# A change to a kernel

A Trainium2 kernel in raw Bass. Each change is traced through the code before it is run; then its result is given, and at the end why.

## The inputs

From the reference program:

~~~python
kernel_name = 'mk_decoder_postln_d1_seqx_r4_ef8fb2'
~~~

The reference program's inputs, by name, type and shape:

~~~text
x: float32 [16, 256, 256]
ctx_1024: float32 [16, 77, 256]
L0_attn_in_w: float32 [512, 256]
L0_attn_in_b: float32 [512]
L0_attn_conv_w: float32 [512, 1, 4]
L0_attn_conv_b: float32 [512]
L0_attn_xp_w: float32 [32, 512]
L0_attn_xp_b: float32 [32]
L0_attn_out_w: float32 [256, 16]
L0_attn_out_b: float32 [256]
L0_xattn_gamma_media: float32 [256]
L0_xattn_beta_media: float32 [256]
L0_xattn_gamma_lat: float32 [256]
L0_xattn_beta_lat: float32 [256]
L0_xattn_Wq: float32 [256, 1024]
L0_xattn_bq: float32 [1024]
L0_xattn_Wkv: float32 [256, 2048]
L0_xattn_bkv: float32 [2048]
L0_xattn_Wo: float32 [1024, 256]
L0_xattn_bo: float32 [256]
L0_ffn_expert_embeddings: float32 [8, 256]
L0_ffn_first_linear: float32 [8, 512, 256]
L0_ffn_second_linear: float32 [8, 256, 512]
~~~

## The kernel

This version passes the check below. Parts that the changes do not touch are left out, as marked.

~~~python
from contextlib import ExitStack
import concourse.bass as bass
from concourse import mybir
ACT = mybir.ActivationFunctionType
ALU = mybir.AluOpType
AX = mybir.AxisListType
F32 = mybir.dt.float32
F32R = mybir.dt.float32r
BF16 = mybir.dt.bfloat16
U32 = mybir.dt.uint32
H = 8
E = 8
NC = 77
NK = 333
NP = 334
ROW = 272
EPS = 1e-5
FAR = 65536.0
C_INB, C_CB, C_CW, C_XPB, C_BQ, C_BKV, C_GM, C_BM, C_GL, C_BL, C_E = 0, 4, 8, 24, 25, 33, 49, 51, 53, 55, 57
C_END = 73
K_ID, K_TRI, K_IOTA, K_BASE, K_TOK, K_DUMP = 0, 128, 256, 272, 288, 290
K_END = 294
RANK = dict(Q=-1.3, K=-1.3, q=-1.2, k=-1.2, V=-1.0, Vc=-1.0, v=-1.0, vc=-1.0, S=-0.6, m=-0.5, x=-0.5, r=-0.4,
            T0=0.0, T1=0.0, pt0=0.0, pt1=0.0, PV=0.3, o=0.3, W=0.6, s1=-4.0, s1x=8.0, rt=8.0, rtx=2.0,
            wt=0.0, wv=0.0, ws=0.0, wg=0.0, gs=1, kvl=1, xl=1, pc=1, fT=-0.55)
class Program:
    LAG = {"tensor": dict(tensor=200, scalar=197, vector=196, gpsimd=200, sync=100),
           "scalar": dict(tensor=300, scalar=150, vector=152, gpsimd=175, sync=100),
           "vector": dict(tensor=256, scalar=128, vector=127, gpsimd=155, sync=100),
           "gpsimd": dict(tensor=200, scalar=110, vector=58, gpsimd=88, sync=100),
           "sync": dict(tensor=100, scalar=100, vector=100, gpsimd=100, sync=100)}
    WAIT = dict(tensor=RANK["wt"], vector=RANK["wv"], scalar=RANK["ws"], gpsimd=RANK["wg"], sync=0.0)
    def __init__(self, nc, sem):
        self.nc = nc
        self.sem = sem
        self.ops = {}
        self.turns = {}
    def op(self, engine, name, waits, cost, rank, issue):
        assert name not in self.ops, name
        self.ops[name] = dict(engine=engine, name=name, waits=list(waits), cost=cost, rank=rank,
                              issue=issue, slot=None, late=0.0, move=0.0)
    def dma(self, engine, name, waits, slot, rank, issue, cost=470.0, kb=256):
        self.op(engine, name, waits, cost, rank, issue)
        self.ops[name].update(slot=slot, late=1900.0, move=kb * 1024 / 350.0)
    def order(self):
        for o in self.ops.values():
            o["waits"] = [w for w in o["waits"] if w is not None]
            for w in o["waits"]:
                assert w in self.ops, (o["name"], w)
        left = {n: len(set(o["waits"])) for n, o in self.ops.items()}
        after = {}
        for n, o in self.ops.items():
            for w in set(o["waits"]):
                after.setdefault(w, []).append(n)
        ready, end, moved = {}, {}, 0.0
        engines = sorted({o["engine"] for o in self.ops.values()})
        cand = {g: [] for g in engines}
        free = {g: 0.0 for g in engines}
        queue = {g: [] for g in engines}
        for n, o in self.ops.items():
            if not left[n]:
                ready[n] = 0.0
                cand[o["engine"]].append(n)
        todo = len(self.ops)
        while todo:
            best = None
            for g in engines:
                if cand[g]:
                    s = max(free[g], min(ready[n] for n in cand[g]))
                    if best is None or s < best[0]:
                        best = (s, g)
            assert best is not None, [n for n in left if left[n]][:20]
            s, g = best
            near = s + self.WAIT[g]
            n = min((n for n in cand[g] if ready[n] <= near), key=lambda n: (self.ops[n]["rank"], ready[n]))
            s = max(s, ready[n])
            cand[g].remove(n)
            o = self.ops[n]
# ... lines 79 to 85 left out
            for m in after.get(n, ()):
                left[m] -= 1
                if not left[m]:
                    ready[m] = max(end[w] + self.LAG[self.ops[w]["engine"]][self.ops[m]["engine"]]
                                   for w in self.ops[m]["waits"])
                    cand[self.ops[m]["engine"]].append(m)
        self.planned = max(end.values())
        self.endt = end
        return queue
    def emit(self):
        queue = self.order()
        wanted = {w for o in self.ops.values() for w in o["waits"]}
        count, mark = {}, {}
        for g, ops in queue.items():
# ... lines 100 to 107 left out
        def run(g):
            def body(eng):
                seen = {}
                for o in queue.get(g, ()):
                    need = {}
                    for w in o["waits"]:
                        s, v = mark[w]
                        need[s] = max(v, need.get(s, 0))
                    for s, v in need.items():
                        if seen.get(s, 0) < v:
                            eng.wait_ge(sems[s], v)
                            seen[s] = v
                    last = o["issue"](eng)
                    if o["name"] in mark:
                        last.then_inc(sems[mark[o["name"]][0]], 16 if o["slot"] else 1)
            return body
        with self.nc.Block() as block:
            block.sync(run("sync"))
            block.tensor(run("tensor"))
            block.scalar(run("scalar"))
            block.vector(run("vector"))
            block.gpsimd(run("gpsimd"))
def decoder_layer(nc, x, xT, ctx_in, cols, consts, in_w, xp_w, out_w, Wq, Wkv, Wo, bo, w1, w2, out):
    NT = x.shape[0]
    RK = RANK
    NB = NT // 256
    CAP = NT // E
    CT = CAP // 128
    NI = NB * H
    SCALE = 128.0 ** -0.5
    xs = nc.dram_tensor("xs", [NT, ROW], F32, kind="Internal").ap()
    acc = nc.dram_tensor("acc", [NT + CAP, 256], F32, kind="Internal").ap()
    es = ExitStack()
    with es:
        sem = lambda name: es.enter_context(nc.semaphore(name))
        P = Program(nc, sem)
        op, dma = P.op, P.dma
        class Arena:
            def __init__(self, name, size, dt):
                self.t = es.enter_context(nc.sbuf_tensor(name, [128, size], dt))
                self.size, self.at = size, 0
# ... lines 149 to 162 left out
        R = Arena("R", 37200, F32R)
        F = Arena("F", 14700, F32)
        WQ = [R.take(2, 1024) for _ in range(2)]
        r_wkv = R.at
        WKV = [R.take(2, 2048) for _ in range(2)]
        r_wo = R.at
        WO = [R.take(8, 256) for _ in range(2)]
        r_s1 = R.at
        INW = [R.take(2, 512) for _ in range(2)]
        XPW = [R.take(4, 80) for _ in range(2)]
        OW = R.take(256)
        XS = [R.take(2, 256) for _ in range(2)]
        GS = [R.take(4, 256) for _ in range(2)]
        YS = R.take(256)
        XT2 = [R.take(2, 256) for _ in range(2)]
        ES = R.take(2, 40)
        KV = [[R.take(2, NP) for _ in range(2)] for _ in range(2)]
        QS = [[R.take(256) for _ in range(2)] for _ in range(3)]
        KS = [[R.take(NP) for _ in range(2)] for _ in range(3)]
        VS = [[R.take(3, 256) for _ in range(2)] for _ in range(2)]
        PTS = [[R.take(768) for _ in range(2)] for _ in range(2)]
        OS = [[R.take(256) for _ in range(2)] for _ in range(2)]
        FW1 = [[R.take(2, 512, at=b + 1024 * k) for k in range(2)] for b in (r_s1, r_wkv)]
        FW2 = [[R.take(4, 256, at=b + 2048 + 1024 * k) for k in range(2)] for b in (r_s1, r_wkv)]
        FX = [[R.take(2, CAP, at=r_wkv + 4096 + 2048 * s + 2 * CAP * k) for k in range(2)] for s in range(2)]
        FI = [[R.take(4, CAP, at=b + 4 * CAP * k) for k in range(2)] for b in (0, r_wo)]
        CO = F.take(C_END)
        KO = F.take(K_END)
        BQS = F.take(H)
        HXB = F.take(1)
        MH = F.take(4)
        RUN = F.take(E)
        BO = F.take(256)
        f_s1 = F.at
        XTR = [F.take(2, 256) for _ in range(2)]
        XR = [F.take(2, 256) for _ in range(2)]
        HP = F.take(4, 259)
        Z = F.take(4, 256)
        ZP = F.take(256)
        TH = F.take(4, 256)
        A, TB, ZB, YF = [F.take(256) for _ in range(4)]
# ... lines 204 to 206 left out
        LT = F.take(2, 256)
        CR = F.take(256)
        CZ = F.take(256)
        CTX = F.take(2, NC)
# ... lines 211 to 213 left out
        PM = [F.take(2, NP) for _ in range(2)]
# ... lines 215 to 217 left out
        LGT = F.take(256)
        LG = F.take(2, 8)
        M8 = F.take(2, 8)
        IF = F.take(2, 2)
        DW = F.take(2, 4)
        GT = F.take(2)
        OH = F.take(2, 2, 8)
        V8 = F.take(2, 8)
        G8 = F.take(2, 8)
        PR = F.take(2, 2, 8)
        SL = F.take(2, 2)
        NM = F.take(2, 2)
        RS = F.take(2, 2)
# ... lines 231 to 234 left out
        STG = [F.take(1024, at=k) for k in (f_pm, f_x1b, f_z1)]
        INIT = F.take(CT, ROW, at=f_y2 - 4 * ROW)
        INIT_ALL = F.take(4 * ROW, at=f_y2 - 4 * ROW)
        XSL = [F.take(CT, ROW, at=f_s1 + 5400 + CT * ROW * s) for s in range(2)]
        YO = [F.take(CT, 256, at=f_s1 + 5400 + 2 * 1088 + CT * 256 * s) for s in range(2)]
        RW1 = [F.take(2, 512, at=f_s1 + 2048 * s) for s in range(2)]
        RW2 = [F.take(4, 256, at=f_s1 + 2048 * s + 1024) for s in range(2)]
        NCH = NT // 256
        AC = [F.take(2, 256, at=f_s1 + 512 * s) for s in range(NCH)]
        assert f_s1 + 5400 + 2 * 1088 + 2 * 1024 <= f_y2 and f_s1 + 512 * NCH <= f_y2
        I8 = es.enter_context(nc.sbuf_tensor("I8", [128, 2, 8], U32))
        IX = es.enter_context(nc.sbuf_tensor("IX", [128, 2, 4], U32))
        IE = es.enter_context(nc.sbuf_tensor("IE", [128, 2, 4], U32))
        TRI = es.enter_context(nc.sbuf_tensor("TRI", [128, 128], BF16))
        ONE = es.enter_context(nc.sbuf_tensor("ONE", [128, 128], BF16))
        OHB = es.enter_context(nc.sbuf_tensor("OHB", [128, 2, 8], BF16))
        PS = es.enter_context(nc.psum_tensor("PS", [128, 8 * 512], F32))
        bank = lambda k: PS[:, 512 * k:512 * (k + 1)]
        SA = [bank(0), bank(1)]
        PT = PS[:, 1024:1024 + 768]
        PO = PS[:, 1024 + 768:2048]
        PW = bank(4)
        D0, D1, D2 = bank(5), bank(6), bank(7)
        ident = KO[:, K_ID:K_ID + 128]
        pre = lambda i, name, *a: name.format(*a) if i >= 0 else None
        tc = lambda n: 65 + 1.04 * n
        ac = lambda n: 94 + 0.833 * n
        pc = lambda n: 150 + 2.1 * n
        def hi_lo(tag, raw, hi, lo, n, waits, rank, scale=1.0, free=(), lo_on="vector", rows=slice(0, 128)):
            op("scalar", tag + ".h", [*waits, *free], ac(n), rank,
               lambda e: e.activation(hi, raw, ACT.Copy, scale=scale))
            if lo_on == "gpsimd":
                op("gpsimd", tag + ".l", [tag + ".h", *waits, *free], pc(n), rank,
                   lambda e: e.tensor_tensor(lo, raw, hi.bitcast(F32), ALU.subtract))
                return
            op("vector", tag + ".l", [tag + ".h", *waits, *free], tc(n), rank,
               lambda e: e.scalar_tensor_tensor(lo, raw, scale, hi.bitcast(F32), ALU.mult, ALU.subtract))
        def split3(e, dst, w, xr, first, last):
            for n, (i, j) in enumerate(((0, 0), (0, 1), (1, 0))):
                r = e.matmul(dst, w[i], xr[j], start=first and n == 0, stop=last and n == 2,
                             skip_group_check=True)
            return r
# ... lines 277 to 296 left out
        for tag, src, view, W, scale, a, rank, n, lo_on in raw_in:
# ... lines 298 to 305 left out
        STG_FREE = ["wv1.l", "wo1.l"]
        XPR = F.take(4, 32, at=f_y2)
        OWR = F.take(256, at=f_y2 + 128)
# ... lines 309 to 332 left out
        XPW_OK = ["xpw0.l", "xpw1.l", "xpw.s0", "xpw.s1"]
        OW_OK = ["ow0", "ow1", "ow.l", "ys.z"]
        op("gpsimd", "es.z", [], 100, -40, lambda e: e.memset(ES.bitcast(F32), 0.0))
        CE = CO[:, C_E:C_E + 16].rearrange("p (a b) -> p a b", a=2)
# ... lines 337 to 355 left out
        INIT_OK = "init.acc"
        def norm(tag, kind, src, dst, waits, rank, free=(), again=(), rows=128, tiles=2,
                 on=("vector", "scalar")):
            st, mv, rs, nr = stats[kind]
            r = slice(0, rows)
            ag = list(again)
            for t in range(tiles):
                op("vector", f"{tag}.s{t}", [*waits, *ag], 345, rank,
                   lambda e, t=t: e.bn_stats(st[r, t, :], src(t)))
                op("vector", f"{tag}.m{t}", [f"{tag}.s{t}", *ag], 80, rank,
# ... lines 366 to 385 left out
        def d2(name, ends):
            d2_end[name] = ends
# ... lines 388 to 400 left out
        def d2_turn(name):
            k = d2_place.get(name, 0)
            return ("turn", d2_order[k - 1]) if k else None
        def stage1(b):
# ... lines 405 to 420 left out
            for j in range(2):
                def mm(e, j=j):
                    for m in (2 * j, 2 * j + 1):
                        for c in range(2):
                            w = [INW[k][:, c, 128 * m:128 * m + 128] for k in range(2)]
                            r = split3(e, B_in[j][:, 256 * (m % 2):256 * (m % 2) + 256], w,
                                       [XS[k][:, c, :] for k in range(2)], m % 2 == 0 and c == 0, c == 1)
                    return r
                op("tensor", f"in{b}.{j}", [f"xl{b}.l", f"inw{j}.l", d2_turn(f"in{b}.{j}")], 1320, rk(0.1 + 0.1 * j), mm)
                d2(f"in{b}.{j}", [f"hp{b}.{2 * j}", f"hp{b}.{2 * j + 1}"])
                for m in (2 * j, 2 * j + 1):
# ... lines 432 to 439 left out
                    for k in range(1, 4):
# ... lines 441 to 448 left out
                        op("vector", f"z{b}.{m}.{k}", [f"z{b}.{m}.{k - 1}"], 396, rk(0.2),
                           lambda e, m=m, k=k, cw=cw: e.scalar_tensor_tensor(
                               Z[:, m, :], HP[:, m, 3 - k:259 - k], cw(3 - k), Z[:, m, :], ALU.mult, ALU.add))
            for k, (m0, m1) in enumerate(parts):
                n, ms = 256 * (m1 - m0), slice(m0, m1)
                op("scalar", f"th{b}.{k}", [f"z{b}.{m}.3" for m in range(m0, m1)] + [f"gs{p}.{j}.l" for j in (range(2) if b == 1 else range(1 if b else 0))], ac(n),
# ... lines 455 to 460 left out
            def xp(e):
                for m in range(4):
                    r = split3(e, B_xp[0:80, 0:256], [XPW[k][:, m, :] for k in range(2)],
                               [GS[k][:, m, :] for k in range(2)], m == 0, m == 3)
                return r
            op("tensor", f"xp{b}", [*[f"gs{b}.{k}.l" for k in range(len(parts))], *XPW_OK, d2_turn(f"xp{b}")], 1320, rk(0.5), xp)
            d2(f"xp{b}", [f"ea{b}", f"tb{b}", f"zb{b}", f"bb{b}"])
            op("scalar", f"ea{b}", [f"xp{b}", pre(p, "scan{}", p)], 420, rk(0.5),
# ... lines 469 to 486 left out
            def mo(e):
                for t in range(2):
                    r = e.matmul(B_out[:, 256 * t:256 * t + 256], YS[0:96, 128 * t:128 * t + 128], OW[0:96, :],
                                 start=t == 0, stop=True, skip_group_check=True)
                return r
            op("tensor", f"out{b}", [f"ys{b}.l", f"yh{b}.2", *OW_OK, d2_turn(f"out{b}")], 220, rk(0.6), mo)
            d2(f"out{b}", [f"y1{b}"])
            op("vector", f"y1{b}", [f"out{b}", f"ld.x{b}", *([f"n1{p}.{k}" for k in ("x0", "x1", "z0", "z1")] if b else [])], 600, rk(0.6),
               lambda e: e.tensor_tensor(Y1.rearrange("p t n -> p (t n)"), B_out,
                                         XR[s].rearrange("p t n -> p (t n)"), ALU.add))
            st, mv, rs, nr = stats["a"]
            again = [f"n1{p}.{k}" for k in ("x0", "x1", "z0", "z1")] if b else []
            for t in range(2):
                op("vector", f"n1{b}.s{t}", [f"y1{b}", *again], 335, rk(0.65),
# ... lines 501 to 510 left out
            op("vector", f"n1{b}.n", [f"n1{b}.r", *again], 80, rk(0.65),
               lambda e: e.scalar_tensor_tensor(nr.rearrange("p (a b) -> p a b", a=2),
                                                mv[:, :, 0].unsqueeze(1).to_broadcast([128, 2, 2]), -1.0,
                                                rs.rearrange("p (a b) -> p a b", a=2), ALU.mult, ALU.mult))
            for k, dst, on in (("z", Z1, ("vector", "scalar")), ("x", X1B[b % 3], ("scalar", "scalar"))):
                old = [pre(p, "zT{}", p), "wk0.l"] if k == "z" else [pre(b - 3, "y2{}", b - 3), *STG_FREE]
                f = rk(0.68) if k == "z" else rk(0.8)
                for t in range(2):
                    c = t if k == "x" else 2 + t
                    if on[t] == "scalar":
                        op("scalar", f"n1{b}.{k}{t}", [f"n1{b}.n", *old], 409, f,
                           lambda e, t=t, c=c, dst=dst: e.activation(dst[:, t, :], Y1[:, t, :], ACT.Identity,
                                                                     bias=nr[:, c:c + 1], scale=rs[:, c:c + 1]))
                        continue
                    op("vector", f"n1{b}.{k}{t}", [f"n1{b}.r", *old], 323, f,
                       lambda e, t=t, c=c, dst=dst: e.tensor_scalar(dst[:, t, :], Y1[:, t, :], mv[:, t, 0:1],
                                                                    rs[:, c:c + 1], ALU.subtract, ALU.mult))
            n2 = [f"n1{b}.z0", f"n1{b}.z1"]
            X1 = X1B[b % 3]
            op("gpsimd", f"x1b{b}", [f"n1{b}.x0", f"n1{b}.x1", "ld.bo"], 1230, rk(0.8),
               lambda e: e.tensor_tensor(X1, X1, BO.unsqueeze(1).to_broadcast([128, 2, 256]), ALU.add))
            def zt(e):
                for c in range(2):
                    for t in range(2):
                        r = e.transpose(B_z[:, 256 * c + 128 * t:256 * c + 128 * t + 128],
                                        Z1[:, t, 128 * c:128 * c + 128], ident)
                return r
            op("tensor", f"zT{b}", [*n2, "ld.consts", d2_turn(f"zT{b}")], 450, rk(0.75), zt)
            d2(f"zT{b}", [f"lt{b}.0", f"lt{b}.1"])
            for c in range(2):
                op("vector", f"lt{b}.{c}", [f"zT{b}", "ld.cols", "wk0.l", pre(p, "kv{}.l", p)], 455, rk(0.75),
                   lambda e, c=c: e.tensor_scalar(LT[:, c, :], B_z[:, 256 * c:256 * c + 256],
                                                  CO[:, C_GL + c:C_GL + c + 1], CO[:, C_BL + c:C_BL + c + 1],
                                                  ALU.mult, ALU.add))
            q = 8 * (b - 2) + 7
            old = [pre(b - 2, w, q) for w in ("Q{}", "K{}")] + [pre(b - 2, w, q // 2) for w in ("V{}", "Vc{}")]
            hi_lo(f"kv{b}", LT, KV[s][0][:, :, 0:256], KV[s][1][:, :, 0:256], 512,
                  [f"lt{b}.0", f"lt{b}.1"], rk(0.8), free=old, lo_on=aside("kvl"))
            dma("sync", f"ld.c{b}", [pre(p, "nc{}.a0", p)], "ld.c", early(-95, -64.8),
                lambda e: e.dma_start(CR[0:NC, :], ctx_in[b]), kb=77)
            n3 = norm(f"nc{b}", "c", lambda t: CR[0:NC, :], lambda t: CZ[0:NC, :], [f"ld.c{b}"], rk(0),
                      free=[pre(p, "cT{}", p)], again=[pre(p, "nc{}.a0", p)], rows=NC, tiles=1)
            def ct(e):
                for c in range(2):
                    r = e.transpose(B_c[:, NC * c:NC * c + NC], CZ[0:NC, 128 * c:128 * c + 128],
                                    KO[0:NC, K_ID:K_ID + NC])
                return r
            op("tensor", f"cT{b}", [*n3, "ld.consts", d2_turn(f"cT{b}")], 130, rk(0), ct)
            d2(f"cT{b}", [f"ct{b}.0", f"ct{b}.1"])
            for c in range(2):
                op("vector", f"ct{b}.{c}", [f"cT{b}", "ld.cols", pre(p, "kc{}.l", p)], 270, rk(0),
                   lambda e, c=c: e.tensor_scalar(CTX[:, c, :], B_c[:, NC * c:NC * c + NC],
                                                  CO[:, C_GM + c:C_GM + c + 1], CO[:, C_BM + c:C_BM + c + 1],
                                                  ALU.mult, ALU.add))
            hi_lo(f"kc{b}", CTX, KV[s][0][:, :, 256:NK], KV[s][1][:, :, 256:NK], 154,
                  [f"ct{b}.0", f"ct{b}.1"], rk(0.1), free=old)
        def head(b, h):
            i = 8 * b + h
            s, s2, half = b % 2, i % 2, h // 4
            kv = KV[s]
            Qb, Kb, Pb, Ob = QS[i % 3], KS[i % 3], PM[s2], OS[s2]
            pr = i // 2
            Vb = VS[pr % 2]
            ready = [f"kv{b}.l", f"kv.z0{s}", f"kv.z1{s}"]
            def proj(e, W, off, dst, n):
                for c in range(2):
                    r = split3(e, dst[:, 0:n], [W[k][:, c, off:off + 128] for k in range(2)],
                               [kv[k][:, c, 0:n] for k in range(2)], c == 0, c == 1)
                return r
            first = i % 2 == 0
            begin = (lambda *names: names) if i == 0 else (lambda *names: ())
            op("tensor", f"Q{i}", [*ready, f"wq{half}.l", pre(i - 1, "q{}.l", i - 1) if first else f"vl{pr}"],
               660, i + RK["Q"], lambda e: proj(e, WQ, 128 * h, D0, 256))
            op("scalar", f"q{i}.h", [f"Q{i}", "bqs", pre(i - 3, "S{}.1", i - 3)], 358, i + RK["q"],
               lambda e: e.activation(Qb[0], D0[:, 0:256], ACT.Identity, bias=BQS[:, h:h + 1]))
            op("vector", f"q{i}.l", [f"q{i}.h"], 400, i + RK["q"],
               lambda e: e.scalar_tensor_tensor(Qb[1], D0[:, 0:256], BQS[:, h:h + 1], Qb[0].bitcast(F32),
                                                ALU.add, ALU.subtract))
            op("tensor", f"K{i}", [*ready, *begin("lt0.0", "lt0.1"), f"kc{b}.l", f"wk{half}.l",
                                   pre(i - 1, "k{}.l", i - 1) if first else f"vcl{pr}"],
               850, i + RK["K"], lambda e: proj(e, WKV, 128 * h, D1, NP))
            bk = CO[:, C_BKV + h:C_BKV + h + 1]
            op("scalar", f"k{i}.h", [f"K{i}", pre(i - 3, "S{}.1", i - 3)], 424, i + RK["k"],
               lambda e: e.activation(Kb[0], D1[:, 0:NP], ACT.Identity, bias=bk))
            op("vector", f"k{i}.l", [f"k{i}.h"], 480, i + RK["k"],
               lambda e: e.scalar_tensor_tensor(Kb[1], D1[:, 0:NP], bk, Kb[0].bitcast(F32), ALU.add, ALU.subtract))
            if first:
                vo = 1024 + 128 * h
                def vproj(e, dst, a, m, one):
                    for c in range(2):
                        r = split3(e, dst, [kv[k][:, c, a:a + m] for k in range(2)],
                                   [WKV[k][:, c, vo:vo + 256] for k in range(2)], c == 0 and one, c == 1)
                    return r
                def v01(e):
                    vproj(e, D0[:, 0:256], 0, 128, True)
                    return vproj(e, D0[:, 256:512], 128, 128, False)
                vfree = pre(pr - 2, "PV{}", 2 * (pr - 2) + 1)
                op("tensor", f"V{pr}", [*ready, f"wv{half}.l", f"q{i}.l"], 1310, i + RK["V"], v01)
                op("scalar", f"vh{pr}", [f"V{pr}", vfree], 478, i + RK["v"],
                   lambda e: e.activation(Vb[0][:, 0:2, :], D0.rearrange("p (a b) -> p a b", a=2), ACT.Copy))
                op("vector", f"vl{pr}", [f"vh{pr}"], 600, i + RK["v"],
                   lambda e: e.tensor_tensor(Vb[1][:, 0:2, :], D0.rearrange("p (a b) -> p a b", a=2),
                                             Vb[0][:, 0:2, :].bitcast(F32), ALU.subtract))
                op("tensor", f"Vc{pr}", [*ready, f"kc{b}.l", f"wv{half}.l", f"k{i}.l"], 655, i + RK["Vc"],
                   lambda e: vproj(e, D1[0:NC, 0:256], 256, NC, True))
                op("scalar", f"vch{pr}", [f"Vc{pr}", vfree], 264, i + RK["vc"],
                   lambda e: e.activation(Vb[0][0:NC, 2, :], D1[0:NC, 0:256], ACT.Copy))
                op("vector", f"vcl{pr}", [f"vch{pr}"], 335, i + RK["vc"],
                   lambda e: e.tensor_tensor(Vb[1][0:NC, 2, :], D1[0:NC, 0:256], Vb[0][0:NC, 2, :].bitcast(F32),
                                             ALU.subtract))
            nm, rs = NM[:, s2, :], RS[:, s2, :]
            for t in range(2):
                op("tensor", f"S{i}.{t}", [f"q{i}.l", f"k{i}.l", pre(i - 1, "x{}.{}", i - 1, t),
                                          *begin(f"hp0.{2 * t}", f"hp0.{2 * t + 1}")], 420, i + RK["S"],
                   lambda e, t=t: split3(e, SA[t][:, 0:NP], [Qb[k][:, 128 * t:128 * t + 128] for k in range(2)],
                                         Kb, True, True))
                op("vector", f"m{i}.{t}", [f"S{i}.{t}", pre(i - 2, "x{}.{}", i - 2, t)], 411, i + RK["m"],
                   lambda e, t=t: e.tensor_reduce(nm[:, t:t + 1], SA[t][:, 0:NK], AX.X, ALU.max, negate=True))
                op("scalar", f"x{i}.{t}", [f"m{i}.{t}", pre(i - 2, "T{}.0", i - 2), pre(i - 2, "T{}.1", i - 2), pre(i - 2, "r{}", i - 2),
                                           *STG_FREE], 515, i + RK["x"],
# ... lines 631 to 637 left out
            Tb = PTS[s2]
            for u, (k0, k1, n, cost) in enumerate(((0, 2, 128, 440), (2, 3, NC, 220))):
                def tr(e, k0=k0, k1=k1, n=n):
                    for k in range(k0, k1):
                        for t in range(2):
                            r = e.transpose(PT[0:n, 256 * k + 128 * t:256 * k + 128 * t + 128],
                                            Pb[:, t, 128 * k:128 * k + n], ident)
                    return r
                c = slice(256 * k0, 256 * k1)
                op("tensor", f"T{i}.{u}", [f"p{i}.0", f"p{i}.1", pre(i - 1, "o{}.l" if u else "pt{}.0.l", i - 1),
                                          *begin(*(["y10"] if u else ["ea0", "tb0", "zb0", "bb0"]))],
                   cost, i + RK[f"T{u}"], tr)
                op("scalar", f"pt{i}.{u}.h", [f"T{i}.{u}", pre(i - 2, "PV{}", i - 2)], ac(256 * (k1 - k0)) - 42, i + RK[f"pt{u}"],
# ... lines 651 to 654 left out
            def pv(e):
                for k in range(3):
                    n = 128 if k < 2 else NC
                    c0 = 128 * (h % 2)
                    r = split3(e, PO, [Vb[j][0:n, k, c0:c0 + 128] for j in range(2)],
                               [Tb[j][0:n, 256 * k:256 * k + 256] for j in range(2)], k == 0, k == 2)
                return r
            op("tensor", f"PV{i}", [f"pt{i}.0.l", f"pt{i}.1.l", f"vl{pr}", f"vcl{pr}"], 980, i + RK["PV"], pv)
            bv = CO[:, C_BKV + 8 + h:C_BKV + 9 + h]
            op("scalar", f"o{i}.h", [f"PV{i}", pre(i - 2, "W{}", i - 2)], 358, i + RK["o"],
# ... lines 665 to 667 left out
            def mw(e):
                for t in range(2):
                    r = split3(e, PW[:, 256 * t:256 * t + 256], [Ob[k][:, 128 * t:128 * t + 128] for k in range(2)],
                               [WO[k][:, h, :] for k in range(2)], h == 0 and t == 0, h == 7)
                return r
            op("tensor", f"W{i}", [f"o{i}.l", f"wo{half}.l", pre(b - 1, "y2{}", b - 1) if h == 0 else None,
                                    *begin("ct0.0", "ct0.1")],
               655, i + RK["W"], mw)
        def route(b):
            s, p = b % 2, b - 1
            X = X2E[s]
            rk = lambda f: 8 * b + RK["rt"] + RK["rtx"] * f
            free = [pre(b - 2, "st{}", b - 2)] + [pre(b - 2, "sc{}.{}", b - 2, k) for k in range(4)]
            if b < 2:
                free = [INIT_OK]
            op("vector", f"y2{b}", [f"W{8 * b + 7}", f"x1b{b}", pre(p, "n4{}.a1", p), pre(p, "n4{}.a0", p),
                                    "xpw0.l", "xpw1.l", "ow.l"], 600, rk(0) - 1,
               lambda e: e.tensor_tensor(Y2.rearrange("p t n -> p (t n)"), PW,
                                         X1B[b % 3].rearrange("p t n -> p (t n)"), ALU.add))
            n4 = norm(f"n4{b}", "d", lambda t: Y2[:, t, :], lambda t: X[:, t, 0:256], [f"y2{b}"], rk(0),
                      free=free, again=[pre(p, "n4{}.a0", p), pre(p, "n4{}.a1", p)])
            dma("sync", f"st{b}", n4, f"st{s}", rk(0), lambda e: e.dma_start(
                acc[256 * b:256 * b + 256, :].rearrange("(t p) n -> p t n", p=128), X[:, :, 0:256]))
            op("vector", f"id{b}", [*n4, *free, "ld.consts"], 80, rk(0),
               lambda e: e.tensor_scalar(X[:, :, 256], KO[:, K_TOK:K_TOK + 2], 256.0 * b, None, ALU.add))
            def rt(e):
                for c in range(2):
                    for t in range(2):
                        r = e.transpose(D2[:, 256 * c + 128 * t:256 * c + 128 * t + 128],
                                        X[:, t, 128 * c:128 * c + 128], ident)
                return r
            op("tensor", f"rT{b}", [*n4, d2_turn(f"rT{b}")], 450, rk(0.1), rt)
            d2(f"rT{b}", [f"x2t{b}.h", f"x2t{b}.l"])
            D2v = D2.rearrange("p (c n) -> p c n", c=2)
            hi_lo(f"x2t{b}", D2v, XT2[0], XT2[1], 512, [f"rT{b}"], rk(0.1), free=[pre(p, "lg{}", p)])
            def lg(e):
                for c in range(2):
                    for k in range(2):
                        r = e.matmul(D2[0:40, 0:256], ES[:, c, :], XT2[k][:, c, :],
                                     start=c == 0 and k == 0, stop=c == 1 and k == 1)
                return r
            op("tensor", f"lg{b}", [f"x2t{b}.h", f"x2t{b}.l", "es.l", d2_turn(f"lg{b}")], 440, rk(0.2), lg)
            d2(f"lg{b}", [f"lgc{b}"])
            op("vector", f"lgc{b}", [f"lg{b}", pre(p, "lgT{}", p)], 335, rk(0.2),
               lambda e: e.tensor_copy(LGT[0:40, :], D2[0:40, 0:256]))
            def lt(e):
                for t in range(2):
                    r = e.transpose(D2[:, 40 * t:40 * t + 40], LGT[0:40, 128 * t:128 * t + 128],
                                    KO[0:40, K_ID:K_ID + 40])
                return r
            op("tensor", f"lgT{b}", [f"lgc{b}", d2_turn(f"lgT{b}")], 100, rk(0.3), lt)
            d2(f"lgT{b}", [f"l7{b}", f"l8{b}"])
            v = lambda name, waits, issue, f=0.4, cost=90: op("vector", f"{name}{b}", waits, cost, rk(f), issue)
            n = lambda name: f"{name}{b}"
            o = lambda name: pre(p, "{}{}", name, p)
# ... lines 723 to 725 left out
            v("l8", [n("l7")], lambda e: e.tensor_tensor(LG, LG, D2l[:, :, 32:40], ALU.add))
# ... lines 727 to 754 left out
            def cum(e):
                m = lambda dst, w, t, a, z: e.matmul(D2[:, 8 * dst:8 * dst + 8], w[:, :], OHB[:, t, :], start=a,
                                                     stop=z, skip_group_check=True)
                m(0, TRI, 0, True, True)
                m(1, ONE, 0, False, False)
                m(1, TRI, 1, False, True)
                m(2, ONE, 0, False, False)
                return m(2, ONE, 1, False, True)
            op("tensor", n("cum"), [n("ob"), "tri", "one", d2_turn(f"cum{b}")], 130, rk(0.5), cum)
            d2(f"cum{b}", [n("pos"), n("run")])
            v("pos", [n("cum"), o("run"), "run.z", o("pr1."), o("pr0.")], lambda e: e.tensor_tensor(
                V8, D2[:, 0:16].rearrange("p (a b) -> p a b", a=2),
                RUN.unsqueeze(1).to_broadcast([128, 2, 8]), ALU.add), 0.5)
            v("run", [n("pos")], lambda e: e.tensor_tensor(RUN, RUN, D2[:, 16:24], ALU.add), 0.5)
            v("g8", [n("pos"), o("v8")], lambda e: e.scalar_tensor_tensor(
                G8, V8, 1.0 / FAR, KO[:, K_BASE:K_BASE + 16].rearrange("p (a b) -> p a b", a=2),
                ALU.mult, ALU.add), 0.5)
            v("v8", [n("g8")], lambda e: e.scalar_tensor_tensor(V8, V8, float(CAP), G8, ALU.is_gt, ALU.add), 0.5)
            for j in range(2):
                v(f"pr{j}.", [n("v8"), *ohs, o("sl")],
                  lambda e, j=j: e.tensor_tensor(PR[:, j], OH[:, j], V8, ALU.mult), 0.5)
            v("sl", [n("pr0."), n("pr1."), o("sx")],
              lambda e: e.tensor_reduce(SL.rearrange("p a b -> p (a b)"), PR.rearrange("p a b c -> p (a b) c"),
                                        AX.X, ALU.add), 0.5)
            old = [pre(b - 2, "sc{}.{}", b - 2, k) for k in range(4)]
            v("sx", [n("sl"), *old], lambda e: e.tensor_scalar(
                IX[:, s, :], SL.rearrange("p a b -> p (a b)"), FAR, FAR, ALU.mult, ALU.add), 0.5)
            for k in range(4):
                dma("gpsimd", f"sc{b}.{k}", [n("sx"), *n4, n("id"), n("w80."), n("w81."), INIT_OK], f"sc{s}",
                    rk(0.6), lambda e, k=k: e.indirect_dma_start(
                        out=xs, out_offset=bass.IndirectOffsetOnAxis(ap=IX[:, s, k:k + 1], axis=0),
                        in_=X[:, k % 2, :], in_offset=None, bounds_check=NT - 1, oob_is_err=False), cost=1050,
                    kb=136)
        lastq = NI - 1
        S1_DONE = [f"out{NB - 1}", f"y1{NB - 1}", f"gs{NB - 1}.0.l", f"ys{NB - 1}.l", f"xp{NB - 1}"]
        QKV_DONE = [f"Q{lastq}", f"K{lastq}", f"V{lastq // 2}", f"Vc{lastq // 2}"]
        ROUTED = [f"sc{b}.{k}" for b in (NB - 2, NB - 1) for k in range(4)]
        W1B = [5, 6, 7, 4]
        def expert(g):
            s = g % 2
            X, Y, IH, W1, W2 = XSL[s], YO[s], FI[s], FW1[s], FW2[s]
            rk = lambda f: 8 * NB + 10 + 8 * g + 8 * f
            start = S1_DONE if s == 0 else [*QKV_DONE, *S1_DONE]
            p = g - 1
            for k, (raw, src, W, after) in enumerate(((RW1[s], w1[g], W1, "U"), (RW2[s], w2[g], W2, "Y"))):
                dma("sync", f"ld.f{g}.{k}", [*S1_DONE, pre(g - 2, "fw{}.{}.l", g - 2, k)], f"ld.f{s}{k}", rk(-2),
                    lambda e, raw=raw, src=src: e.dma_start(raw, src), kb=512)
# ... lines 802 to 804 left out
            dma("sync", f"ld.g{g}", [*ROUTED, *S1_DONE, pre(g - 2, "yo{}.{}", g - 2, CT - 1), pre(g - 2, "fT{}", g - 2),
                                     f"n4{NB - 1}.a0", pre(g - 2, "ie{}", g - 2)],
                f"ld.g{s}", rk(-1.5), lambda e: e.dma_start(
                    X, xs[g * CAP:(g + 1) * CAP, :].rearrange("(t p) n -> p t n", p=128)), kb=136 * CT)
            op("vector", f"ie{g}", [f"ld.g{g}"] + [pre(g - 2, "sa{}.{}", g - 2, t) for t in range(CT)], 90, rk(0),
               lambda e: e.tensor_copy(IE[:, s, 0:CT], X[:, :, 256]))
            def ft(e):
                for c in range(2):
                    for t in range(CT):
                        r = e.transpose(SA[c][:, 128 * t:128 * t + 128], X[:, t, 128 * c:128 * c + 128], ident)
                return r
            op("tensor", f"fT{g}", [f"ld.g{g}", pre(p, "fx{}.1.l", p), f"x{lastq}.0", f"x{lastq}.1"], 880, rk(RK["fT"]) if g else rk(0), ft)
            for c in range(2):
                free = QKV_DONE if g < 2 else [f"U{g - 2}.3"]
# ... lines 819 to 823 left out
            for m in range(4):
                pb = bank(W1B[m])[:, 0:CAP]
                def up(e, m=m, pb=pb):
                    for c in range(2):
                        r = split3(e, pb, [W1[k][:, c, 128 * m:128 * m + 128] for k in range(2)],
                                   [FX[s][k][:, c, :] for k in range(2)], c == 0, c == 1)
                    return r
                free = [pre(p, "i{}.{}.l", p, m)] if g else [f"y2{NB - 1}", f"run{NB - 1}", f"pos{NB - 1}",
                                                            f"k{lastq}.l", f"q{lastq}.l"]
                op("tensor", f"U{g}.{m}", [f"fx{g}.0.l", f"fx{g}.1.l", f"fw{g}.0.l", *free], 1320,
                   rk(0.2 + 0.1 * m), up)
                free = [pre(g - 2, "Y{}.{}", g - 2, CT - 1)] if g > 1 else [*QKV_DONE, f"W{lastq}"]
# ... lines 836 to 840 left out
            for t in range(CT):
                pb = bank(2 + t % 2)[:, 0:256]
                def down(e, t=t, pb=pb):
                    for m in range(4):
                        r = split3(e, pb, [IH[k][:, m, 128 * t:128 * t + 128] for k in range(2)],
                                   [W2[k][:, m, :] for k in range(2)], m == 0, m == 3)
                    return r
                k = g * CT + t - 2
                free = f"yo{k // CT}.{k % CT}" if k >= 0 else f"o{lastq}.l"
                op("tensor", f"Y{g}.{t}", [f"i{g}.{m}.l" for m in range(4)] + [f"fw{g}.1.l", free], 1320,
                   rk(0.6 + 0.1 * t), down)
                op("scalar", f"yo{g}.{t}", [f"Y{g}.{t}"] + [pre(g - 2, "sa{}.{}", g - 2, k) for k in range(CT)]
                   + [f"n4{NB - 1}.a0"],
                   480, rk(0.6 + 0.1 * t), lambda e, t=t, pb=pb: e.activation(
                       Y[:, t, :], pb, ACT.Copy, scale=X[:, t, 257 + g:258 + g]))
                dma("gpsimd", f"sa{g}.{t}", [f"yo{g}.{t}", f"ie{g}"] + [pre(p, "sa{}.{}", p, k) for k in range(CT)]
                    + [f"st{NB - 1}", f"st{NB - 2}", INIT_OK],
                    f"sa{s}", rk(0.8 + 0.1 * t), lambda e, t=t: e.indirect_dma_start(
                        out=acc, out_offset=bass.IndirectOffsetOnAxis(ap=IE[:, s, t:t + 1], axis=0),
                        in_=Y[:, t, :], in_offset=None, bounds_check=NT + CAP - 1, oob_is_err=True,
                        compute_op=ALU.add), cost=1050, kb=128)
        def finish():
            added = [f"sa{g}.{t}" for g in (E - 2, E - 1) for t in range(CT)]
            st, mv, rs, nr = tail_stats
            rk = 8 * NB + 8 * E + 40
            on = ("vector", "scalar", "gpsimd", "scalar")
            for n in range(NCH):
                rows = slice(256 * n, 256 * n + 256)
                dma("sync", f"ld.a{n}", added, f"ld.a{n}", rk + n,
                    lambda e, n=n, rows=rows: e.dma_start(AC[n], acc[rows, :].rearrange("(t p) n -> p t n", p=128)))
                for t in range(2):
                    k = 2 * n + t
                    op("vector", f"f.s{k}", [f"ld.a{n}"], 345, rk + n,
                       lambda e, n=n, t=t, k=k: e.bn_stats(st[:, k, :], AC[n][:, t, :]))
                    op("vector", f"f.m{k}", [f"f.s{k}"], 80, rk + n,
                       lambda e, k=k: e.bn_aggr(mv[:, k, :], st[:, k, :]))
                c = slice(2 * n, 2 * n + 2)
                op("vector", f"f.v{n}", [f"f.m{2 * n + t}" for t in range(2)], 80, rk + n,
                   lambda e, c=c: e.tensor_scalar(rs[:, c], mv[:, c, 1], EPS, None, ALU.add))
                op("gpsimd", f"f.r{n}", [f"f.v{n}", "mh"], 640, rk + n,
                   lambda e, c=c: e.tensor_tensor(rs[:, c], rs[:, c], MH[:, 0:2], ALU.pow))
                op("vector", f"f.n{n}", [f"f.r{n}"], 80, rk + n,
                   lambda e, c=c: e.scalar_tensor_tensor(nr[:, c], mv[:, c, 0], -1.0, rs[:, c], ALU.mult, ALU.mult))
                for t in range(2):
                    k = 2 * n + t
                    g = on[k % 4]
                    a = AC[n][:, t, :]
                    if g == "scalar":
                        f = lambda e, a=a, k=k: e.activation(a, a, ACT.Identity, bias=nr[:, k:k + 1],
                                                             scale=rs[:, k:k + 1])
                    else:
                        f = lambda e, a=a, k=k: e.tensor_scalar(a, a, rs[:, k:k + 1], nr[:, k:k + 1],
                                                                ALU.mult, ALU.add)
                    op(g, f"f.o{k}", [f"f.n{n}"], 490, rk + n, f)
                dma("sync", f"st.o{n}", [f"f.o{2 * n + t}" for t in range(2)], "st.o", rk + n,
                    lambda e, n=n, rows=rows: e.dma_start(out[rows, :].rearrange("(t p) n -> p t n", p=128), AC[n]))
            op("sync", "end", [f"st.o{n}" for n in range(NCH)], 10, rk + 50, lambda e: None)
        for b in range(NB):
            stage1(b)
            for h in range(H):
                head(b, h)
            route(b)
        for g in range(E):
            expert(g)
        finish()
        for o in P.ops.values():
            flat = []
            for w in o["waits"]:
                flat += d2_end[w[1]] if isinstance(w, tuple) else [w]
            o["waits"] = flat
        P.sizes = (R.at, F.at)
        P.emit()
        return P
def layout(inputs):
    import numpy as np
    f = lambda n: np.asarray(inputs[n], dtype=np.float32)
    L = {}
    xx = f("x")
    nt = xx.shape[0] * xx.shape[1]
    cap = nt // E
    L["x"] = xx.reshape(nt, 256)
    L["xT"] = xx.reshape(nt, 256).T
    L["ctx_in"] = f("ctx_1024")
    cols = np.zeros((128, C_END), np.float32)
    part = lambda v: v.reshape(-1, 128).T
    cols[:, C_INB:C_INB + 4] = part(f("L0_attn_in_b"))
    cols[:, C_CB:C_CB + 4] = part(f("L0_attn_conv_b"))
    cols[:, C_CW:C_CW + 16] = f("L0_attn_conv_w").reshape(4, 128, 4).transpose(1, 0, 2).reshape(128, 16)
    cols[0:16, C_XPB] = f("L0_attn_xp_b")[0:16]
    cols[32:48, C_XPB] = f("L0_attn_xp_b")[16:32]
    cols[:, C_BQ:C_BQ + 8] = part(f("L0_xattn_bq"))
    cols[:, C_BKV:C_BKV + 16] = part(f("L0_xattn_bkv"))
    cols[:, C_GM:C_GM + 2] = part(f("L0_xattn_gamma_media"))
    cols[:, C_BM:C_BM + 2] = part(f("L0_xattn_beta_media"))
    cols[:, C_GL:C_GL + 2] = part(f("L0_xattn_gamma_lat"))
    cols[:, C_BL:C_BL + 2] = part(f("L0_xattn_beta_lat"))
    cols[:, C_E:C_E + 16] = f("L0_ffn_expert_embeddings").T.reshape(2, 128, 8).transpose(1, 0, 2).reshape(128, 16)
    L["cols"] = cols
    k = np.zeros((128, K_END), np.float32)
    k[:, K_ID:K_ID + 128] = np.eye(128)
    k[:, K_TRI:K_TRI + 128] = np.triu(np.ones((128, 128)))
    k[:, K_IOTA:K_IOTA + 16] = np.tile(np.arange(8), 2)
    k[:, K_BASE:K_BASE + 16] = np.tile((cap * np.arange(8) - 1 - FAR) / FAR, 2)
# ... lines 944 to 955 left out
    L["w2"] = f("L0_ffn_second_linear").transpose(0, 2, 1).reshape(E, 4, 128, 256).transpose(0, 2, 1, 3)
    return {n: np.ascontiguousarray(a) for n, a in L.items()}
_INS = ["x", "xT", "ctx_in", "cols", "consts", "in_w", "xp_w", "out_w", "Wq", "Wkv", "Wo", "bo", "w1", "w2"]
def kernel(**inputs):
# ... lines 960 to 964 left out
    L = layout(inputs)
    arrays, args = {}, []
    for name in _INS:
        a = L[name]
        arrays[f"in_{name}_dram"] = a
        args.append(nc.dram_tensor(f"in_{name}_dram", a.shape, _mybir.dt.from_np(a.dtype), kind="ExternalInput").ap())
    nt = L["x"].shape[0]
    args.append(nc.dram_tensor("out_0_dram", [nt, 256], F32, kind="ExternalOutput").ap())
    decoder_layer(nc, *args)
    r = _run(nc, [arrays], core_ids=[0])
    return _np.asarray(r.results[0]["out_0_dram"]).reshape(nt // 256, 256, 256)
~~~

## The check

Each version is built for the chip and then run in the instruction-level simulator with its race detector on. The run must end, and the outputs must be finite and agree with the reference within bounds. A version can fail by a data race, a semaphore race, a deadlock, NaN or inf, wrong values, a read of memory that it has not written, or a refusal by the build. The simulator fills memory that was never written with NaN and refuses most reads of bytes that still belong to an earlier tile. The race detector takes semaphore waits and drains, with what follows from them, as order. Queue order serves between TensorE's matmuls and transposes, except in the row-tile case below; on another engine it does not order a compute instruction's write after an earlier compute instruction's read, whatever the distance. It also counts as data races, when nothing orders them, two engines on one PSUM bank and 32-partition quadrant, reads included; two matmuls from different row tiles of one tiling mode into one bank and quadrant; and two Pool instructions in which different Q7 cores both read or both write the same 16 partitions, the cores being counted from each operand's start partition. A wait on an engine's compute instruction covers its earlier compute instructions. Most reads of SBUF or PSUM bytes last written under another tensor's name are refused, padding included.

## Change 1, to the kernel above

~~~diff
--- before.py
+++ after.py
@@ -23,6 +23,11 @@
 RANK = dict(Q=-1.3, K=-1.3, q=-1.2, k=-1.2, V=-1.0, Vc=-1.0, v=-1.0, vc=-1.0, S=-0.6, m=-0.5, x=-0.5, r=-0.4,
             T0=0.0, T1=0.0, pt0=0.0, pt1=0.0, PV=0.3, o=0.3, W=0.6, s1=-4.0, s1x=8.0, rt=8.0, rtx=2.0,
             wt=0.0, wv=0.0, ws=0.0, wg=0.0, gs=1, kvl=1, xl=1, pc=1, fT=-0.55)
+WARM0 = ["one"] * 4 + ["ld.inw0", "inw0.h", "inw0.l", "hp0.1", "z0.0.0", "z0.0.1", "z0.1.2", "z0.2.1", "z0.2.2", "z0.2.3",
+         "th0.0", "g0.0", "th0.1", "g0.1", "gs0.0.l", "ea0", "tb0", "a0", "zb0", "bb0", "scan0", "yh0.0", "ys0.l",
+         "y10", "n10.s0", "n10.s1", "n10.v", "n10.r", "n10.n", "n10.z0", "lt0.0", "lt0.1", "kv0.h"]
+WARM1 = ["y2{}", "n4{}.s0", "n4{}.v", "n4{}.r", "n4{}.a1", "x2t{}.h", "lgc{}", "l8{}", "e{}", "oh1.1.{}", "pos{}",
+         "v8{}", "sx{}", "sc{}.0", "sc{}.1", "sc{}.2", "sc{}.3", "ld.g0", "ie0", "fx0.0.h", "fx0.0.l"]
 class Program:
     LAG = {"tensor": dict(tensor=200, scalar=197, vector=196, gpsimd=200, sync=100),
            "scalar": dict(tensor=300, scalar=150, vector=152, gpsimd=175, sync=100),
@@ -579,7 +584,7 @@
                 return r
             first = i % 2 == 0
             begin = (lambda *names: names) if i == 0 else (lambda *names: ())
-            op("tensor", f"Q{i}", [*ready, f"wq{half}.l", pre(i - 1, "q{}.l", i - 1) if first else f"vl{pr}"],
+            op("tensor", f"Q{i}", [*ready, *begin(f"warm{len(WARM0) - 1}"), f"wq{half}.l", pre(i - 1, "q{}.l", i - 1) if first else f"vl{pr}"],
                660, i + RK["Q"], lambda e: proj(e, WQ, 128 * h, D0, 256))
             op("scalar", f"q{i}.h", [f"Q{i}", "bqs", pre(i - 3, "S{}.1", i - 3)], 358, i + RK["q"],
                lambda e: e.activation(Qb[0], D0[:, 0:256], ACT.Identity, bias=BQS[:, h:h + 1]))
@@ -895,6 +900,16 @@
                 dma("sync", f"st.o{n}", [f"f.o{2 * n + t}" for t in range(2)], "st.o", rk + n,
                     lambda e, n=n, rows=rows: e.dma_start(out[rows, :].rearrange("(t p) n -> p t n", p=128), AC[n]))
             op("sync", "end", [f"st.o{n}" for n in range(NCH)], 10, rk + 50, lambda e: None)
+        def keep_warm(name, waits, dst, n, rank):
+            def body(e):
+                for _ in range(n):
+                    r = e.matmul(dst[:, 0:128], ONE[:, :], ONE[:, :], start=True, stop=True)
+                return r
+            op("tensor", name, ["one", *waits], 56 * n, rank, body)
+        for n, w in enumerate(WARM0):
+            keep_warm(f"warm{n}", [w], D0, 16, 1e5 + n)
+        for n, w in enumerate(WARM1):
+            keep_warm(f"warm.r{n}", [f"o{NI - 1}.l", w.format(NB - 1)], bank(2), 16, 1e5 + n)
         for b in range(NB):
             stage1(b)
             for h in range(H):
~~~

### Trace

1. Hunks in order.
 - Hunk 1 adds two name lists. `WARM0` has 33 entries (four `"one"`, then 29 stage-1 names). `WARM1` has 21 entries, for the last route and expert 0.
 - Hunk 2 gives `Q0` a wait on `warm32` (`len(WARM0) - 1`).
 - Hunk 3 adds `keep_warm`: 16 bf16 matmuls of `ONE` by `ONE` per op, on the tensor queue with rank `1e5 + n`. `warm{n}` writes `D0[:, 0:128]` (bank 5). `warm.r{n}` writes `bank(2)[:, 0:128]` and waits on `o{NI - 1}.l` plus one listed name.

2. Is the matmul legal? `ONE` is `[128, 128]` BF16, and `cum` already multiplies it by a BF16 operand. The output is 128 fp32 columns, 512 of a bank's 2048 bytes, in PSUM. K is 128 and both operands start at partition 0. Each matmul has `start=True, stop=True`, so no group stays open. Its bytes come from op `one`, which every warm op waits on. This closes.

3. Is bank 5 free before `Q0`? The first-use waits show where stage 1 of batch 0 puts its PSUM results. `S0` waits on `hp0.*` (banks 0, 1), `T0.0` on `ea0`, `tb0`, `zb0`, `bb0` (bank 2), `T0.1` on `y10` (bank 3), `W0` on `ct0.*` (bank 4), and `K0` on `lt0.*` (bank 6). `Q0` had no such entry, so bank 5 was unused. The definitions of `B_in` and its siblings are left out, but those waits agree with each other.

4. Can a warm op of the first list land in bank 5 after `Q0`? `Q0` waits only on `warm32`, which waits on `kv0.h`.
 - `kv0.h` waits on `lt0.0` and `lt0.1`, which follow `zT0`, `n10.z*`, `y10`, `out0` and back to `in0.*`. The listed names are on that path as far as it is printed, so they become ready earlier.
 - `order` picks the lowest rank among ready ops, and `1e5 + n` rises with n, so `warm0` to `warm31` are queued before `warm32`.
 - Matmuls start and complete in program order by the Trainium skill's TensorE page, and nobody reads the warm results. `Q0` then starts with `start=True`.
 No cycle arises either: `kv0.h` does not need `Q0`.

5. Is bank 2 free when `warm.r0` starts? Its last readers are `pt{lastq}.0.h` and `.l`. `PV{lastq}` waits on `pt{i}.0.l`, `o{i}.h` on `PV{i}`, and `.l` follows `.h`. The wait on `o127.l` (with NB = 16, below) therefore covers the reads. Bank 2 is not in the route path, which uses `D2` (bank 7) and `PW` (bank 4).

6. Can a warm op of the second list fall after `Y0.0`, which writes bank 2 and has no wait on `warm.r20`? The size of `XSL` in the arena assert (1088 each = 4 * 272) suggests CT = 4, CAP = 512, NT = 4096, NB = 16.
 - After `fT0` ends at time 0, `fx0.0.h` ends near 197 + 521 = 718 and `fx0.0.l` near 718 + 152 + 597 = 1467.
 - If built like `hi_lo`, `fx0.1.l` ends near 2064, making `U0.0` ready near 2320.
 - `warm.r17` to `warm.r19` at 56 * 16 = 896 each end at 2688. `U0.0` outranks `warm.r20`, so that one is left over.
 - The four `U0.m` then run. `Y0.0` needs `i0.3.l`, more than a microsecond after `U0.3`. `U1.0` must still wait for `fx1.*`. A gap before `Y0.0` is likely, and `warm.r20` goes there.
 No printed wait enforces it; on the planned times it holds, and queue order between TensorE writes then suffices. This stays a possible fault, not the leading one.

7. Which semaphores do the new waits use? For compute names the mark is the engine's counter, so an engine wait covers earlier instructions. DMA names differ: `last.then_inc(sems[mark[o["name"]][0]], 16 if o["slot"] else 1)`, and `dma` sets a slot. The route scatters are issued as `dma("gpsimd", f"sc{b}.{k}", [...], f"sc{s}", ...)`, so all four k of one batch share slot `sc{s}`. For b = 15 that is `sc1`.

8. What orders the four scatters among themselves? Each waits on `sx15`, `n4`, `id15`, `w80.15`, `w81.15` and `INIT_OK`. None waits on another, so all four can be in flight together.

9. Did the passing code ever wait for one of them alone? The printed waits always take the whole group. `free` in `route` lists `sc{b-2}.{k}` for k in 0..3; `old` before `sx` does the same; `ROUTED` lists all four of the last two batches. `need[s] = max(v, ...)` reduces each to the full count of that slot, which only all increments together can reach. The `sa{s}` waits likewise use every t, and `end` takes every `st.o{n}`.

10. What does the change do? `WARM1` holds `"sc{}.0"`, `"sc{}.1"`, `"sc{}.2"`, `"sc{}.3"` as separate entries. `warm.r13` waits on `one`, `o127.l` and `sc15.0` only.
 - On slot `sc1` seven earlier odd batches (1 to 13) gave 7 * 4 * 16 = 448, so the four scatters bring it to 464, 480, 496, 512.
 - `warm.r13` emits `wait_ge(sc1, 464)`, `warm.r14` 480, `warm.r15` 496, `warm.r16` 512. The tensor queue has no earlier wait on `sc1` among the printed ops, so `seen` does not suppress them.
 - By the time the value is between 448 and 464, `sc15.1` may already be posting its own +1s.

11. Does a rule make those increments ordered? The Trainium skill's DMA page says the opposite: the participating engines finish independently, and with two DMAs in flight on one semaphore a wait for the first count can pass through the second's early completions. It asks for one semaphore per in-flight slot. So the wait for 464 can be met by increments of `sc15.0` or `sc15.1` in any mix. The data consequence is nil, since warm matmuls read only `ONE`, but the wait itself is ambiguous.

12. Could the left-out lines of `emit` split a slot into several semaphores? They build `count`, `mark` and `sems`, and are partly left out. The printed increment is 16 per slotted op, and the group-only waits everywhere fit one semaphore per slot. The verdict rests on that reading.

13. Other DMA names: `ld.inw0` has an unseen slot; `ld.g0` uses `ld.g0` alone, and `ld.g2` waits on later ops (`ie0`, `fT0`). Several listed names (`a0`, `e15`, `oh1.1.15`, `fx0.0.h`) are defined in left-out lines; a missing one would trip the assert in `order`, but nothing points to it.

14. Weighing: bank use and deadlock close, and the placement of `warm.r20` before `Y0.0` is only scheduled. The partial waits on `sc1` are present on any schedule that issues the four scatters unordered. Forecast: a semaphore race at `warm.r13` to `warm.r15`, with the doubt being the unseen semaphore allocation.

Verdict before the run: it fails with a semaphore race (chance of passing: 24 in 100).

### Result

The version failed with a semaphore race.

~~~text
SemaphoreRace: PE (I-9374) waits for semaphore $102 s_sc1 >= 464, which can be met by Pool (I-19034) (incremented it to 464) and also by Pool (I-19043) (incremented it to 512): on hardware the wait may pass after either.
~~~

## Trying a fix

Steps 7 to 11 found it: `warm.r13` emits `s_sc1 >= 464`, yet unordered scatter I-19043 can supply increments as well as I-19034. A repair must wait for all four scatters, 512. Step 6's unenforced bank 2 order, from the same list, gets a wait at `Y0.0`.

~~~diff
--- before.py
+++ after.py
@@ -853,5 +853,6 @@
                 k = g * CT + t - 2
                 free = f"yo{k // CT}.{k % CT}" if k >= 0 else f"o{lastq}.l"
-                op("tensor", f"Y{g}.{t}", [f"i{g}.{m}.l" for m in range(4)] + [f"fw{g}.1.l", free], 1320,
+                last = f"warm.r{len(WARM1) - 1}" if k == -2 else None
+                op("tensor", f"Y{g}.{t}", [f"i{g}.{m}.l" for m in range(4)] + [f"fw{g}.1.l", free, last], 1320,
                    rk(0.6 + 0.1 * t), down)
                 op("scalar", f"yo{g}.{t}", [f"Y{g}.{t}"] + [pre(g - 2, "sa{}.{}", g - 2, k) for k in range(CT)]
@@ -910,5 +911,6 @@
             keep_warm(f"warm{n}", [w], D0, 16, 1e5 + n)
         for n, w in enumerate(WARM1):
-            keep_warm(f"warm.r{n}", [f"o{NI - 1}.l", w.format(NB - 1)], bank(2), 16, 1e5 + n)
+            ends = [f"sc{NB - 1}.{k}" for k in range(4)] if w.startswith("sc") else [w.format(NB - 1)]
+            keep_warm(f"warm.r{n}", [f"o{NI - 1}.l", *ends], bank(2), 16, 1e5 + n)
         for b in range(NB):
             stage1(b)
~~~

`warm.r13` to `warm.r16` now need the full 512, as `ROUTED` does, so no partial count remains. `ld.g0` is safe, since `ld.g2` follows `ie0`. `Y0.0` follows `warm.r20`, which needs only `fx0.0.l` and `o127.l`, so no cycle arises. The four warm ops become ready together, which can move the planned order. The unseen slot of `ld.inw0` is the main doubt, but the run got past its wait. Chance of passing: 88 in 100.

The patched version passed the check.

The run confirms that waiting for all four scatters removes the partial counts; the patched version was not run on a chip. It cures the fault, keeps every warm burst, and gives up spreading four bursts over the scatters' completions. The `Y0.0` guard was not tested alone, so its need is unproven. The try's "A repair must wait for all four scatters" is too strict: a semaphore for each scatter would also let a wait name one of them. The forecast's "needs only `fx0.0.l` and `o127.l`" is false: `keep_warm` also adds `one`. No other place to mend shows.

## Why change 1 failed

The rule is on the Trainium skill's DMA page: with two DMAs in flight on one semaphore, a wait for the first can pass through the other's increments. Before the change, the printed waits on scatters always took all four of a batch, and only the full count matters there.

A chip could pass the wait early too, but the warm matmuls read only `ONE`, so by the code no data is harmed.

The trace in hindsight. The trace's forecast was right, by the right cause, steps 7 to 11.

Step 1 is false: "`WARM0` has 33 entries (four `"one"`, then 29 stage-1 names)". It has 37, four and 33. Hence `warm32` is wrong there and in step 4: `Q0` waits on `warm36`, and "`warm32`, which waits on `kv0.h`" is false, since `warm32` waits on `n10.n`.

Step 12 rested on left-out lines of `emit`; the message settles one shared `s_sc1`. Step 6's NB = 16 came from an assert, and the message's first count supports it.

Step 6's possible fault, a late warm op in bank 2 after `Y0.0`, is ruled out by a wait in the patched version. The failing version stopped before that point.

To carry over. When a new instruction waits on one DMA of a group that shares a semaphore and is in flight together, check that the wait asks for the group's full count; a partial count does not identify which DMA landed.
